# A change to a kernel

A Trainium2 kernel in raw Bass. Each change is traced through the code before it is run; then its result is given, and at the end why.

## The inputs

From the reference program:

~~~python
kernel_name = 'mk_gps_d1_gnn_r8_6ba634'
~~~

The reference program's inputs, by name, type and shape:

~~~text
x: float32 [6250, 256]
src: int32 [200000]
dst: int32 [200000]
L0_gnn_W_l: float32 [256, 256]
L0_gnn_b_l: float32 [256]
L0_gnn_W_r: float32 [256, 256]
L0_gnn_W_ln: float32 [256, 256]
L0_mix_w_qkv: float32 [256, 768]
L0_mix_b_qkv: float32 [768]
L0_mix_kln_g: float32 [32]
L0_mix_kln_b: float32 [32]
L0_mix_vln_g: float32 [32]
L0_mix_vln_b: float32 [32]
L0_mix_w1: float32 [256, 256]
L0_mix_b1: float32 [256]
L0_mix_w2: float32 [256, 256]
L0_mix_b2: float32 [256]
L0_ffn_Wr: float32 [256, 8]
L0_ffn_W1s: float32 [256, 1024]
L0_ffn_b1s: float32 [1024]
L0_ffn_W2s: float32 [1024, 256]
L0_ffn_b2s: float32 [256]
L0_ffn_W1p: float32 [8, 256, 1024]
L0_ffn_b1p: float32 [8, 1024]
L0_ffn_W2p: float32 [8, 1024, 256]
L0_ffn_b2p: float32 [8, 256]
~~~

## The kernel

This version passes the check below. Parts that the changes do not touch are left out, as marked.

~~~python
import concourse.bass as bass
from concourse import mybir
from contextlib import ExitStack
F32 = mybir.dt.float32
I32 = mybir.dt.int32
U32 = mybir.dt.uint32
ALU = mybir.AluOpType
ACT = mybir.ActivationFunctionType
AX = mybir.AxisListType.X
RMAX = bass.bass_isa.ReduceOp.max
IND = bass.IndirectOffsetOnAxis
ds = bass.ds
P = 128
NODES, D = 6250, 256
EDGES = 200000
NT = -(-NODES // P)
NP = NT * P
KD = D // P
NKV = NT + NT % 2
U = 4
RING = 4
NI = -(-EDGES // (P * U * RING))
NG = NI * RING
HEADS, HC = 8, 32
NH2 = 2 * HEADS
F = 1024
KF = F // P
E, TOPK = 8, 2
STEPS = NT * TOPK + E
AHEAD = 2
# ... lines 31 to 39 stand in the diff
        self.done = eng.alloc_register("own_done")
        eng.reg_mov(self.done, 0)
    def step(self, ins, constant_wait=False):
        ins.then_inc(self.sem, 1)
        self.eng.reg_add(self.done, self.done, 1)
        if constant_wait:
            self.eng.wait_ge(*self.ready)
        self.eng.wait_ge(self.sem, self.done)
def gps_layer(nc, x, idx, dst, wl, bl, wr, wln, wkv, bkv, wq, bq, kvg, kvb, w1, b1, w2, b2, wrt,
# ... lines 49 to 51 left out
    with ctx:
        def sb(name, shape, dt=F32):
            return ctx.enter_context(nc.sbuf_tensor(name, shape, dt))
# ... lines 55 to 58 left out
        xn_d = nc.dram_tensor("xn_d", [NKV * P, D], F32, kind="Internal").ap()
        xf_d = nc.dram_tensor("xf_d", [PADROWS, D], F32, kind="Internal").ap()
        slot_d = nc.dram_tensor("slot_d", [SLOTS, 2], I32, kind="Internal").ap()
        id_s = sb("id_s", [P, P])
        triu_s = sb("triu_s", [P, P])
        ones_s = sb("ones_s", [P, P])
        zero_s = sb("zero_s", [P, D])
        valid_s = sb("valid_s", [P, NKV])
        iota_s = sb("iota_s", [P, P])
        tcol_s = sb("tcol_s", [P, NT + 1])
# ... lines 69 to 71 left out
        wln_s = sb("wln_s", [P, KD, D])
        bl_s = sb("bl_s", [P, KD])
# ... lines 74 to 81 left out
        w2_s = sb("w2_s", [P, KD, D])
        b2_s = sb("b2_s", [P, D])
        wrt_s = sb("wrt_s", [P, KD, E])
        w1s_s = sb("w1s_s", [P, KD, F])
        b1s_s = sb("b1s_s", [P, KF])
        w2s_s = sb("w2s_s", [P, KF, D])
        b2s_s = sb("b2s_s", [P, D])
# ... lines 89 to 95 stand in the diff
        x_s = region[:, 0:NT * D].rearrange("p (t d) -> p t d", d=D)
        w2p_s = region[:, :].rearrange("p (e j d) -> p e j d", e=E, d=D)
        late = sb("late", [P, NT * RW])
        agg_s = late[:, :].rearrange("p (t d) -> p t d", d=RW)
        dst_s = sb("dst_s", [P, (NG + 1) * U], I32)
        idx_s = [sb(f"idx_s{b}", [P, U], I32) for b in range(RING)]
        ring = [sb(f"ring{b}", [P, U, RW]) for b in range(RING)]
# ... lines 103 to 108 stand in the diff
        xg_s, yg_s, gb2_s = ([late[:, after + (2 * i + h) * D:][:, 0:D] for h in range(2)] for i in range(3))
        after += 6 * D
        b2p_s = late[:, after:after + E * D].rearrange("p (e d) -> p e d", d=D)
        b1p_s = late[:, after + E * D:after + E * (D + KF)].rearrange("p (e j) -> p e j", j=KF)
        after += E * (D + KF)
# ... lines 114 to 120 left out
        flat = work[:, :, :].rearrange("p a b -> p (a b)")
        ext_s, extr_s = flat[:, 0:2 * NS], flat[:, 2 * NS:4 * NS]
        cen_s, sq_s, kvn_s, kvh_s = (work[:, i, :] for i in range(4))
        hid_s = work[:, 0:2, :].rearrange("p a (b c) -> p (a b) c", c=P)
        t1_s, t2_s, t3_s, t4_s = (work[:, 2 + i // 2, i % 2 * D:(i % 2 + 1) * D] for i in range(4))
        xt_s = sb("xt_s", [P, 4, P])
# ... lines 127 to 132 stand in the diff
        mv_s = sb("mv_s", [P, XCH, 2])
        ve_s = sb("ve_s", [P, NH2])
        sd_s = sb("sd_s", [P, NH2])
        rs_s = sb("rs_s", [P, NH2])
        hm_s = sb("hm_s", [P, NH2])
        c_s = sb("c_s", [P, 2])
        rt_s = sb("rt_s", [P, 8, E])
        ri_s = sb("ri_s", [P, E], U32)
        oh_s = sb("oh_s", [P, TOPK, E])
        ohp_s = sb("ohp_s", [P, TOPK, E])
        sel_s = sb("sel_s", [P, E])
        base_s = sb("base_s", [P, E])
        rv_s = sb("rv_s", [P, 16])
        posi_s = sb("posi_s", [P, TOPK], I32)
        pay_s = sb("pay_s", [P, TOPK, 2], I32)
# ... lines 148 to 151 left out
        p_t = pb("p_t", [P, 4, P])
        p_a = pb("p_a", [P, 4, P])
        p_agg1 = pb("p_agg1", [P, 512])
        p_c = pb("p_c", [P, 2, D])
        p_h = [pb(f"p_h{i}", [P, 4, P]) for i in range(2)]
        p_y = pb("p_y", [P, 2, D])
# ... lines 158 to 171 stand in the diff
        block = ctx.enter_context(nc.Block())
        def rows(ap, t, n=P):
            return ap[ds(t * n, n), :]
        loads = [(id_s[:, :], ident), (triu_s[:, :], triu), (valid_s[:, :], valid), (iota_s[:, :], iota),
                 (tcol_s[:, :], tcol), (eoff_s[:, :], eoff), (dst_s[:, :], dst), (wl_s[:, :, :], wl),
# ... lines 177 to 183 left out
        def _(sp):
# ... lines 185 to 193 left out
            sp.wait_ge(S["const"], 3)
            sp.dma_start(xf_d[NP:PADROWS, :], zero_s[:, :]).then_inc(S["xfst"], 16)
            sp.dma_start(out[NP:NP + P // 2, :], zero_s[0:P // 2, :]).then_inc(S["ost"], 16)
            sp.dma_start(xn_d[NT * P:NKV * P, :], zero_s[:, :]).then_inc(S["wts"], 16)
            sp.wait_ge(S["xnst"], 16 * (NT // XCH))
            sp.dma_start(w2p_s, w2p.rearrange("e (j p) d -> p e j d", p=P)).then_inc(S["w2p"], 16)
            def load_idx(b, it):
                sp.dma_start(idx_s[b][:, :], idx[ds(RING * it + b, 1), :, :].squeeze(0)).then_inc(S[f"idx{b}"], 16)
            def next_idx(b, it):
                for u in range(U):
                    sp.wait_ge(s_row[b][u], 16 * it + 16)
                load_idx(b, it + 1)
            def load_kvx(h, it):
                sp.dma_start(kvx_s[h][:, :], rows(xn_d, 2 * it + h)).then_inc(S[f"kvx{h}"], 16)
            for b in range(RING):
# ... lines 209 to 233 stand in the diff
            def load_w1p(h, s):
                e = sp.value_load(tabi_s[0:1, 0, ds(s, 1)], min_val=0, max_val=E - 1)
                sp.dma_start(w1p_s[h][:, :, :], w1p[ds(e, 1), :, :].squeeze(0).rearrange("(k p) f -> p k f", p=P)
                             ).then_inc(S[f"w1p{h}"], 16)
            def load_slots(h, s):
                o = sp.value_load(tabi_s[0:1, 1, ds(s, 1)], min_val=0, max_val=SLOTS - P)
                sp.dma_start(slots_s[:, ds(s, 1), :].squeeze(1), slot_d[ds(o, P), :]).then_inc(S[f"slots{h}"], 16)
# ... lines 241 to 247 left out
            with sp.Fori(0, STEPS // 2) as it:
                for h in range(2):
# ... lines 250 to 254 left out
                    with sp.If_lt(flag, 1):
                        sp.wait_ge(S["yh"], s * KF + KF)
                        load_w1p(h, s + AHEAD)
                    with sp.Else():
                        sp.wait_ge(S["yh"], s * KF + KF)
                        sp.dma_start(tick_s[h], w1p[0, 0:1, 0:KF]).then_inc(S[f"w1p{h}"], 16)
# ... lines 261 to 263 left out
        @block.gpsimd
        def _(pool):
            nc.gpsimd.memset(ones_s[:, :], 1.0).then_inc(S["const"], 1)
            nc.gpsimd.memset(zero_s[:, :], 0.0).then_inc(S["const"], 1)
# ... lines 268 to 275 stand in the diff
                               ).then_inc(S["scat"], 16)
# ... lines 277 to 307 stand in the diff
                pool.indirect_dma_start(out=xg_s[h][:, :], out_offset=None, in_=xf_d,
                                        in_offset=IND(ap=gtok_s[h][:, 0:1], axis=0)).then_inc(S[f"xg{h}"], 16)
            for h in range(2):
                pool.wait_ge(S[f"gtok{h}"], 1)
# ... lines 312 to 318 left out
            with pool.Fori(0, STEPS // 2) as it:
                for h in range(2):
                    pool.wait_ge(S["const"], 3)
# ... lines 322 to 324 left out
                    pool.wait_ge(S["const"], 3)
# ... lines 326 to 337 left out
        def _(act):
            for n in ("kvtc", "sq"):
                act.sem_inc(S[n], 1)
            with act.Fori(0, NT // XCH) as c:
                act.wait_ge(S["ve"], c + 1)
                nc.scalar.activation(sd_s[:, 0:XCH], ve_s[:, 0:XCH], ACT.Sqrt).then_inc(S["sd"], 1)
                act.wait_ge(S["xn"], c + 1)
                act.dma_start(xn_d[ds(c * (XCH * P), XCH * P), :].rearrange("(t p) d -> p t d", p=P),
                              x_s[:, ds(c * XCH, XCH), :]).then_inc(S["xnst"], 16)
            with act.Fori(0, NKV) as m:
                act.wait_ge(S["kvt"], m + 2)
                act.wait_ge(S["proj"], m + 1)
                nc.scalar.activation(xt_s[:, 0:2, :], p_t[:, 0:2, :], ACT.Copy).then_inc(S["kvtc"], 1)
                act.wait_ge(S["cen"], m + 2)
                nc.scalar.activation(sq_s[:, :], cen_s[:, :], ACT.Square).then_inc(S["sq"], 1)
                act.wait_ge(S["ve"], m + NT // XCH + 1)
# ... lines 354 to 387 stand in the diff
                nc.scalar.activation(yxt_s[h], p_t[:, 0:KD, :], ACT.Copy).then_inc(S["ytc"], 1)
            copy_xt(0, 0)
            with act.Fori(0, STEPS // 2) as it:
                for h in range(2):
                    s = 2 * it + h
                    act.wait_ge(S[f"bias{h}"], it + 1)
                    for j in range(KF):
                        act.wait_ge(S["yh"], s * KF + j + 1)
                        nc.scalar.activation(hid_s[:, j, :], p_h[j % 2][:, 0, :], ACT.Gelu,
                                             bias=b1_h[h][:, j:j + 1]).then_inc(S["ygl"], 1)
                        if j == KF // 2:
                            copy_xt(s + 1, 1 - h)
        @block.vector
# ... lines 401 to 407 stand in the diff
                dve.wait_ge(S["xin"], 16 * c + 16)
                for j in range(XCH):
                    i = V.bn_stats(st_s[:, j, :], x_s[:, ds(c * XCH + j, 1), :])
                own.step(i, True)
# ... lines 412 to 414 left out
                V.tensor_scalar(ve_s[:, 0:XCH], mv_s[:, :, 1:2].squeeze(2), EPS, None, ALU.add).then_inc(S["ve"], 1)
# ... lines 416 to 422 left out
            own.step(V.tensor_reduce(ext_s[:, 0:NS], dst_s[:, :].rearrange("p (g u) -> p g u", u=U), AX, ALU.max))
            own.step(V.tensor_reduce(ext_s[:, NS:], dst_s[:, :].rearrange("p (g u) -> p g u", u=U), AX, ALU.min))
            V.tensor_scalar(ext_s[:, NS:], ext_s[:, NS:], -1.0, None, ALU.mult).then_inc(S["ext"], 1)
            dve.wait_ge(S["extr"], 1)
            own.step(V.tensor_copy(tile_i[0:1, 0:NS], extr_s[0:1, 0:NS]))
# ... lines 428 to 436 stand in the diff
                    scalar=tcol_s[:, ds(t, 1)], in1=iota_s[:, :].unsqueeze(1).to_broadcast([P, U, P]),
                    op0=ALU.subtract, op1=ALU.is_equal)
            def add(b, t):
                a = agg_s[:, ds(t, 1), :]
                return V.tensor_tensor(a, a, p_agg[b % 2].unsqueeze(1), ALU.add)
            lo_r, hi_r = dve.alloc_register("lo_dve"), dve.alloc_register("hi_dve")
            def prepare(g, b):
                hi = dve.value_load(span_s[0:1, ds(g, 1)], min_val=0, max_val=NT - 1)
                lo = dve.value_load(span_s[0:1, ds(g + NS, 1)], min_val=0, max_val=NT - 1)
                dve.reg_mov(lo_r, lo)
                dve.reg_mov(hi_r, hi)
                with dve.If_lt(lo_r, hi_r):
                    with dve.Fori(lo, hi) as t:
                        t = dve.snap(t, min_val=0, max_val=NT - 1)
                        hot(g, b, t).then_inc(S["xoneh"], 1)
                        dve.wait_ge(S["const"], 3)
                        dve.wait_ge(S["xpass"], xq)
                        own.step(add(b, t))
                        dve.reg_add(xq, xq, 1)
                hot(g, b, hi).then_inc(S["oneh"], 1)
            def finish(g, b):
                hi = dve.value_load(span_s[0:1, ds(g, 1)], min_val=0, max_val=NT - 1)
                dve.wait_ge(S["const"], 3)
                dve.wait_ge(S["pass_"], g + RING + 1)
                dve.wait_ge(S["added"], g + 1)
                add(b, hi).then_inc(S["added"], 1)
            def center(m):
# ... lines 464 to 467 left out
                V.tensor_tensor(cen_s[:, :].rearrange("p (g c) -> p g c", c=HC), kv3,
                                hm_s[:, :].unsqueeze(2).to_broadcast([P, NH2, HC]), ALU.subtract).then_inc(S["cen"], 1)
                dve.wait_ge(S["sq"], m + 2)
                V.tensor_reduce(ve_s[:, :], sq_s[:, :].rearrange("p (g c) -> p g c", c=HC), AX, ALU.add
                                ).then_inc(S["ssq"], 1)
                dve.wait_ge(S["ssq"], m + 2)
                V.tensor_scalar(ve_s[:, :], ve_s[:, :], 1.0 / HC, EPS, ALU.mult, ALU.add).then_inc(S["ve"], 1)
            def scale(m):
                dve.wait_ge(S["sd"], m + NT // XCH + 1)
# ... lines 477 to 500 left out
            dve.wait_ge(S["kvs"], NKV + 2)
# ... lines 502 to 508 left out
            for c, a in enumerate((mean_s, t1_s)):
                o = 1 - c
                last = V.tensor_copy(a[:, o * P:(o + 1) * P], at[:, c, o * P:(o + 1) * P])
                last = V.tensor_tensor(a[:, c * P:(c + 1) * P], at[:, c, c * P:(c + 1) * P], id_s[:, :], ALU.add)
            last.then_inc(S["atc"], 1)
# ... lines 514 to 539 stand in the diff
                V.tensor_scalar(ve_s[:, 0:1], mv_s[:, 0, 1:2], EPS, None, ALU.add).then_inc(S["ve2"], 1)
                dve.wait_ge(S["sd2"], p + 1)
                own.step(V.reciprocal(rs_s[:, 0:1], sd_s[:, 0:1]))
# ... lines 543 to 578 stand in the diff
            own.step(V.tensor_copy(ntf_s[:, 1, :], nti_s[:, 1, :]))
            own.step(V.memset(ntf_s[:, 2, :], 1.0))
            own.step(V.tensor_tensor_scan(out=ntf_s[:, 3, :], data0=ntf_s[:, 2, :], data1=ntf_s[:, 1, :],
                                          initial=0.0, op0=ALU.mult, op1=ALU.add))
# ... lines 583 to 595 left out
            V.scalar_tensor_tensor(out=tabi_s[:, 1, :], in0=tabf_s[:, 0, :], scalar=float(NP),
                                   in1=tabf_s[:, 2, :], op0=ALU.mult, op1=ALU.add).then_inc(S["tab"], 1)
            def tokens(h, s):
                V.tensor_copy(gtok_s[h][:, :], slots_s[:, ds(s, 1), 0:1].squeeze(1)).then_inc(S[f"gtok{h}"], 1)
            def biases(h, s):
# ... lines 601 to 604 left out
                V.tensor_copy(b1_h[h][:, :], b1p_s[:, ds(e, 1), :].squeeze(1)).then_inc(S[f"bias{h}"], 1)
            dve.wait_ge(S["tab"], 1)
# ... lines 607 to 613 left out
            with dve.Fori(0, STEPS // 2) as it:
                for h in range(2):
                    s = 2 * it + h
                    dve.wait_ge(S["const"], 3)
# ... lines 618 to 620 left out
                    dve.wait_ge(S["const"], 3)
# ... lines 622 to 624 left out
                    V.scalar_tensor_tensor(out=yg_s[h][:, :], in0=y_bank[h], scalar=gate_s[h][:, :], in1=gb2_s[h],
                                           op0=ALU.mult, op1=ALU.add).then_inc(S[f"yg{h}"], 1)
                    dve.wait_ge(S["const"], 3)
                    dve.wait_ge(S[f"yg{h}"], it + 2)
                    biases(h, s + AHEAD)
        @block.tensor
        def _(pe):
# ... lines 632 to 638 stand in the diff
            xq = pe.alloc_register("extra_pe")
            pe.reg_mov(xq, 1)
            lo_r, hi_r = pe.alloc_register("lo_pe"), pe.alloc_register("hi_pe")
            def sums(b):
# ... lines 643 to 645 left out
            def aggregate(it, b):
                g = RING * it + b
                hi = pe.value_load(span_s[0:1, ds(g, 1)], min_val=0, max_val=NT - 1)
                lo = pe.value_load(span_s[0:1, ds(g + NS, 1)], min_val=0, max_val=NT - 1)
                pe.reg_mov(lo_r, lo)
                pe.reg_mov(hi_r, hi)
                for u in range(U):
                    pe.wait_ge(s_row[b][u], 16 * it + 16)
                with pe.If_lt(lo_r, hi_r):
                    with pe.Fori(lo, hi):
                        pe.wait_ge(S["const"], 3)
                        pe.wait_ge(S["xoneh"], xq)
                        sums(b).then_inc(S["xpass"], 1)
                        pe.reg_add(xq, xq, 1)
                pe.wait_ge(S["oneh"], g + 1)
                sums(b).then_inc(S["pass_"], 1)
            def transpose(to, of):
                return nc.tensor.transpose(to, of, id_s[:, :])
            def project(m, h, it):
# ... lines 665 to 670 left out
                pe.wait_ge(S["cen"], m + 1)
                for k in range(KD):
                    mm(p_kv, xt_s[:, k, :], wkv_s[:, k, :], start=k == 0, stop=False)
                mm(p_kv, ones_s[0:1, :], bkv_s[:, :], start=False, stop=True).then_inc(S["proj"], 1)
# ... lines 675 to 714 left out
                       start=k == 0, stop=k == KD - 1)
            pe.wait_ge(S["bqc"], 1)
            for c in range(KD):
                for k in range(KD):
# ... lines 719 to 741 stand in the diff
                        mm(p_a[:, j, :], wl_s[:, k, j * P:(j + 1) * P], xt_s[:, 2 + k, :], start=k == 0, stop=False)
                    for k in range(KD):
                        m = mm(p_a[:, j, :], wr_s[:, k, j * P:(j + 1) * P], xt_s[:, k, :], start=False, stop=k == KD - 1)
                m.then_inc(S["sage"], 1)
                pe.wait_ge(S["gl"], p * KF + 1)
                for j in range(KD):
                    for k in range(KD):
# ... lines 749 to 790 stand in the diff
                pe.wait_ge(S[f"xg{h}"], 16 * n)
                for k in range(KD):
                    m = transpose(p_t[:, k, :], xg_s[h][:, k * P:(k + 1) * P])
                m.then_inc(S["yt"], 1)
            def up(s, h, j):
                pe.wait_ge(S["ygl"], s * KF + j + 1)
                for k in range(KD):
                    m = mm(p_h[j % 2][:, 0, :], w1p_s[h][:, k, j * P:(j + 1) * P], yxt_s[h][:, k, :],
                           start=k == 0, stop=k == KD - 1)
                m.then_inc(S["yh"], 1)
# ... lines 801 to 807 left out
            with pe.Fori(0, STEPS // 2) as it:
                for h in range(2):
# ... lines 810 to 812 left out
                    for j in range(KF):
                        pe.wait_ge(S["ygl"], s * KF + j + 3)
# ... lines 815 to 829 left out
def kernel(**inputs):
# ... lines 831 to 848 left out
    slot0 = np.zeros((SLOTS, 2), np.int32)
# ... lines 850 to 888 left out
~~~

## The check

Each version is built for the chip and then run in the instruction-level simulator with its race detector on. The run must end, and the outputs must be finite and agree with the reference within bounds. A version can fail by a data race, a semaphore race, a deadlock, NaN or inf, wrong values, a read of memory that it has not written, or a refusal by the build. The simulator fills memory that was never written with NaN and refuses most reads of bytes that still belong to an earlier tile. The race detector takes semaphore waits and drains, with what follows from them, as order. Queue order serves between TensorE's matmuls and transposes, except in the row-tile case below; on another engine it does not order a compute instruction's write after an earlier compute instruction's read, whatever the distance. It also counts as data races, when nothing orders them, two engines on one PSUM bank and 32-partition quadrant, reads included; two matmuls from different row tiles of one tiling mode into one bank and quadrant; and two Pool instructions in which different Q7 cores both read or both write the same 16 partitions, the cores being counted from each operand's start partition. A wait on an engine's compute instruction covers its earlier compute instructions. Most reads of SBUF or PSUM bytes last written under another tensor's name are refused, padding included.

## Change 1, to the kernel above

~~~diff
--- before.py
+++ after.py
@@ -31,9 +31,30 @@
 LISTED = 2 * AHEAD
 PADROWS = NP + P
 SLOTS = (E - 1) * NP + (STEPS + LISTED - NT) * P
+assert SLOTS % (2 * P) == 0
 EPS = 1e-5
 XCH = 7
 RW = D + 2
+def node_steps(eng, dn_s, step, plain):
+    p_r, dn_r = eng.alloc_register("tile"), eng.alloc_register("touched")
+    eng.reg_mov(p_r, 0)
+    def both(it):
+        with eng.If_lt(p_r, 1):
+            step(0, it, second=False)
+        with eng.Else():
+            step(eng.snap(p_r, min_val=1, max_val=NT - 1), it)
+        eng.reg_add(p_r, p_r, 1)
+    with eng.Fori(NKV // 2, NI) as it:
+        dn = eng.value_load(dn_s[0:1, ds(it, 1)], min_val=0, max_val=NT - 1)
+        eng.reg_mov(dn_r, dn)
+        with eng.If_lt(p_r, dn_r):
+            both(it)
+        with eng.Else():
+            plain(it)
+    p = eng.snap(p_r, min_val=0, max_val=NT - 1)
+    with eng.Fori(p, NT):
+        both(None)
+    step(NT, None, first=False)
 class Own:
     def __init__(self, eng, sem, ready):
         self.eng, self.sem, self.ready = eng, sem, ready
@@ -89,7 +110,6 @@
         rows4 = sb("rows4", [P, 4, D])
         xr_s, x2_s, xf_s, o_s = (rows4[:, i, :] for i in range(4))
         hmask_s, wq_s = rows4[:, 0:2, :], rows4[:, 2:4, :]
-        kv_s = sb("kv_s", [P, KD, D])
         m1_s = sb("m1_s", [P, KD, D])
         c1_s = sb("c1_s", [P, KD])
         region = sb("region", [P, E * KF * D])
@@ -103,6 +123,7 @@
         onehot = sb("onehot", [P, 2, U, P])
         NS = NG + 1
         span_s = sb("span_s", [1, 2 * NS], I32)
+        dn_s = sb("dn_s", [1, NI], I32)
         tile_i = onehot[0:1, :, :, :].rearrange("p a b c -> p (a b c)")[:, 0:2 * NS].bitcast(I32)
         w1p_s = [late[:, h * KD * F:(h + 1) * KD * F].rearrange("p (k f) -> p k f", f=F) for h in range(2)]
         after = 2 * KD * F
@@ -127,6 +148,7 @@
         xft_s = sb("xft_s", [P, KD, P])
         yxt_s = (xft_s[:, :, :], xt_s[:, 0:KD, :])
         act_s = sb("act_s", [P, 4, P])
+        kv_s = act_s[:, :, :].rearrange("p (c a) b -> p c (a b)", c=KD)
         xnr_s = sb("xnr_s", [P, D])
         mean_s = sb("mean_s", [P, D])
         st_s = sb("st_s", [P, XCH, 6])
@@ -158,14 +180,14 @@
         p_kv = p_a[:, :, :].rearrange("p a b -> p (a b)")
         kvx_s = (xnr_s, mean_s)
         p_agg = (p_agg0[:, 0:RW], p_agg1[:, 0:RW])
-        p_gnn = p_a[:, 2:4, :].rearrange("p a b -> p (a b)")
+        p_mix, p_gnn = (p_a[:, i:i + 2, :].rearrange("p a b -> p (a b)") for i in (0, 2))
         y_bank = (p_y[:, 0, :], p_agg1[:, 0:D])
         _unused = ()
         names = """wts const xin xn xnst aggz ext extr span own_dve
             idx0 idx1 idx2 idx3 oneh pass_ added xoneh xpass
             kvx0 kvx1 kvt kvtc proj cen sq ssq ve sd rsr kvh kvs kvm at atc bqk bqc m1p m1 c1p c1
             xr xnr mean tm tc sage mix1 relu g1 gnn mix2 x2 ve2 sd2 xf xfst txf xfc lg h gl y o ost
-            mx ex sel cnt pay sc tab w2p
+            mx ex sel cnt pos pay sc tab w2p
             slots0 slots1 bp w1p0 w1p1 gtok0 gtok1 bias0 bias1 xg0 xg1 yt ytc yh ygl yy yg0 yg1 scat""".split()
         S = {n: sem(f"s_{n}") for n in names}
         s_row = [[sem(f"s_row{b}_{u}") for u in range(U)] for b in range(RING)]
@@ -209,25 +231,35 @@
                 load_idx(b, 0)
             for h in range(2):
                 load_kvx(h, 0)
+            sp.wait_ge(S["span"], 2)
             with sp.Fori(0, NKV // 2 - 1) as it:
                 for b in range(RING):
                     next_idx(b, it)
                     if b % 2 == 0:
                         sp.wait_ge(S["kvt"], 2 * it + b // 2 + 2)
                         load_kvx(b // 2, it + 1)
-            with sp.Fori(NKV // 2 - 1, NI) as it:
+            with sp.Fori(NKV // 2 - 1, NKV // 2) as it:
                 for b in range(RING):
                     next_idx(b, it)
-            with sp.Fori(0, NT) as p:
-                sp.wait_ge(S["x2"], p + 1)
-                sp.dma_start(xr_s[:, :], rows(x, p)).then_inc(S["xr"], 16)
-                sp.dma_start(xnr_s[:, :], rows(xn_d, p)).then_inc(S["xnr"], 16)
-                sp.wait_ge(S["xf"], p + 1)
-                sp.dma_start(rows(xf_d, p), xf_s[:, :]).then_inc(S["xfst"], 16)
-                sp.wait_ge(S["o"], p + 2)
-                sp.dma_start(rows(out, p), o_s[:, :]).then_inc(S["ost"], 16)
+            def step(p, it, first=True, second=True):
+                if first:
+                    sp.wait_ge(S["x2"], p + 1)
+                    sp.dma_start(xr_s[:, :], rows(x, p)).then_inc(S["xr"], 16)
+                    sp.dma_start(xnr_s[:, :], rows(xn_d, p)).then_inc(S["xnr"], 16)
+                if second:
+                    sp.wait_ge(S["xf"], p)
+                    sp.dma_start(rows(xf_d, p - 1), xf_s[:, :]).then_inc(S["xfst"], 16)
+                if it is not None:
+                    plain(it)
+                if second:
+                    sp.wait_ge(S["o"], p + 1)
+                    sp.dma_start(rows(out, p - 1), o_s[:, :]).then_inc(S["ost"], 16)
+            def plain(it):
+                for b in range(RING):
+                    next_idx(b, it)
+            node_steps(sp, dn_s, step, plain)
             sp.wait_ge(S["tab"], 1)
-            sp.wait_ge(S["sc"], 16 * (2 * NT + 1))
+            sp.wait_ge(S["sc"], 16 * (2 * NT + 2))
             sp.dma_start(b1p_s, b1p.rearrange("e p j -> p e j")).then_inc(S["bp"], 16)
             sp.dma_start(b2p_s, b2p.unsqueeze(0).to_broadcast([P, E, D])).then_inc(S["bp"], 16)
             flag = sp.alloc_register("flag")
@@ -268,8 +300,10 @@
             for b in range(RING):
                 last = nc.gpsimd.memset(ring[b][:, :, D:RW], 1.0)
             last.then_inc(S["const"], 1)
-            pool.dma_start(slot_d.rearrange("(p c) w -> p (c w)", p=P), slot0.rearrange("(p c) w -> p (c w)", p=P)
-                           ).then_inc(S["sc"], 16)
+            for i in range(2):
+                half = slice(i * (SLOTS // 2), (i + 1) * (SLOTS // 2))
+                pool.dma_start(slot_d[half, :].rearrange("(p c) w -> p (c w)", p=P),
+                               slot0[half, :].rearrange("(p c) w -> p (c w)", p=P)).then_inc(S["sc"], 16)
             pool.wait_ge(S["const"], 3)
             for i in (2, 3):
                 pool.dma_start(out[NP + i * P // 4:NP + (i + 1) * P // 4, :], zero_s[0:P // 4, :]
@@ -277,31 +311,49 @@
             pool.wait_ge(S["ext"], 1)
             nc.gpsimd.partition_all_reduce(extr_s[:, :], ext_s[:, :], P, RMAX).then_inc(S["extr"], 1)
             pool.wait_ge(S["xnst"], 16 * (NT // XCH))
+            pool.wait_ge(S["span"], 2)
             turn = pool.alloc_register("turn")
             turn16 = pool.alloc_register("turn16")
             group = pool.alloc_register("group")
             pool.reg_mov(group, 1)
             pool.reg_mov(turn16, 16)
-            with pool.Fori(0, NI) as it:
+            def gather_edges(b):
+                pool.wait_ge(S["const"], 3)
+                pool.wait_ge(S[f"idx{b}"], turn16)
+                pool.wait_ge(S["pass_"], group)
+                for u in range(U):
+                    pool.indirect_dma_start(
+                        out=ring[b][:, u, 0:D], out_offset=None, in_=xn_d,
+                        in_offset=IND(ap=idx_s[b][:, u:u + 1], axis=0)).then_inc(s_row[b][u], 16)
+                pool.reg_add(group, group, 1)
+            def plain(it):
                 for b in range(RING):
-                    pool.wait_ge(S["const"], 3)
-                    pool.wait_ge(S[f"idx{b}"], turn16)
-                    pool.wait_ge(S["pass_"], group)
-                    for u in range(U):
-                        pool.indirect_dma_start(
-                            out=ring[b][:, u, 0:D], out_offset=None, in_=xn_d,
-                            in_offset=IND(ap=idx_s[b][:, u:u + 1], axis=0)).then_inc(s_row[b][u], 16)
-                    pool.reg_add(group, group, 1)
+                    gather_edges(b)
                 pool.reg_add(turn16, turn16, 16)
-            pool.wait_ge(S["sc"], 16)
-            pool.reg_mov(turn, 1)
-            with pool.Fori(0, NT) as p:
+            with pool.Fori(0, NKV // 2) as it:
+                plain(it)
+            def scatter_slots():
                 pool.wait_ge(S["const"], 3)
                 pool.wait_ge(S["pay"], turn)
                 for k in range(TOPK):
                     pool.indirect_dma_start(out=slot_d, out_offset=IND(ap=posi_s[:, k:k + 1], axis=0),
                                             in_=pay_s[:, k, :], in_offset=None).then_inc(S["sc"], 16)
+            def step(p, it, first=True, second=True):
+                for b in range(RING):
+                    if it is not None:
+                        gather_edges(b)
+                    if b == 2 and second:
+                        with pool.If_lt(turn, 2):
+                            pool.reg_add(turn, turn, 0)
+                        with pool.Else():
+                            scatter_slots()
+                if it is not None:
+                    pool.reg_add(turn16, turn16, 16)
                 pool.reg_add(turn, turn, 1)
+            pool.wait_ge(S["sc"], 32)
+            pool.reg_mov(turn, 0)
+            node_steps(pool, dn_s, step, plain)
+            scatter_slots()
             pool.wait_ge(S["xfst"], 16 * NT + 16)
             pool.wait_ge(S["ost"], 16 * NT + 16)
             def gather(h):
@@ -354,34 +406,38 @@
                 nc.scalar.activation(sd_s[:, :], ve_s[:, :], ACT.Sqrt).then_inc(S["sd"], 1)
             act.wait_ge(S["bqk"], 1)
             nc.scalar.activation(c_s[:, 0:2], p_h[1][:, 0, 0:2], ACT.Copy).then_inc(S["bqc"], 1)
-            for n in ("tc", "relu", "g1", "xfc", "gl", "ex"):
+            for n in ("tc", "relu", "g1"):
                 act.sem_inc(S[n], 1)
-            with act.Fori(0, NT) as p:
-                act.wait_ge(S["tm"], p + 1)
-                act.wait_ge(S["mix1"], p + 1)
-                nc.scalar.activation(xt_s[:, :, :], p_t[:, :, :], ACT.Copy).then_inc(S["tc"], 1)
-                act.wait_ge(S["sage"], p + 2)
-                act.wait_ge(S["mix2"], p + 1)
-                for j in range(KD):
-                    r = nc.scalar.activation(act_s[:, j, :], p_a[:, j, :], ACT.Relu, bias=bl_s[:, j:j + 1])
-                r.then_inc(S["relu"], 1)
-                act.wait_ge(S["mix1"], p + 2)
-                for j in range(KD):
-                    r = nc.scalar.activation(act_s[:, 2 + j, :], p_h[0][:, j, :], ACT.Gelu, bias=c1_s[:, j:j + 1])
-                r.then_inc(S["g1"], 1)
-                act.wait_ge(S["ve2"], p + 1)
-                nc.scalar.activation(sd_s[:, 0:1], ve_s[:, 0:1], ACT.Sqrt).then_inc(S["sd2"], 1)
-                act.wait_ge(S["txf"], p + 1)
-                act.wait_ge(S["cnt"], p + 1)
-                nc.scalar.activation(xft_s[:, :, :], p_t[:, 0:KD, :], ACT.Copy).then_inc(S["xfc"], 1)
-                act.wait_ge(S["mx"], p + 1)
-                nc.scalar.activation(rt_s[:, 0, :], p_c[:, 0, 0:E], ACT.Exp, bias=rv_s[:, 1:2],
-                                     accum_out=rv_s[:, 2:3]).then_inc(S["ex"], 1)
-                act.wait_ge(S["y"], p + 1)
-                for j in range(KF):
-                    act.wait_ge(S["h"], p * KF + j + 1)
-                    nc.scalar.activation(hid_s[:, j, :], p_h[j % 2][:, 0, :], ACT.Gelu,
-                                         bias=b1s_s[:, j:j + 1]).then_inc(S["gl"], 1)
+            act.sem_inc(S["gl"], KF + 1)
+            def step(p, it, first=True, second=True):
+                if second:
+                    act.wait_ge(S["txf"], p)
+                    act.wait_ge(S["y"], p)
+                    nc.scalar.activation(xft_s[:, :, :], p_h[1][:, 2:4, :], ACT.Copy).then_inc(S["xfc"], 1)
+                if first:
+                    act.wait_ge(S["tm"], p + 1)
+                    act.wait_ge(S["mix2"], p + 1)
+                    nc.scalar.activation(xt_s[:, :, :], p_t[:, :, :], ACT.Copy).then_inc(S["tc"], 1)
+                    act.wait_ge(S["sage"], p + 1)
+                    for j in range(KD):
+                        r = nc.scalar.activation(act_s[:, j, :], p_a[:, j, :], ACT.Relu, bias=bl_s[:, j:j + 1])
+                    r.then_inc(S["relu"], 1)
+                    act.wait_ge(S["mix1"], p + 1)
+                    for j in range(KD):
+                        r = nc.scalar.activation(act_s[:, 2 + j, :], p_h[0][:, j, :], ACT.Gelu, bias=c1_s[:, j:j + 1])
+                    r.then_inc(S["g1"], 1)
+                if second:
+                    for j in range(KF):
+                        act.wait_ge(S["h"], p * KF + j + 1)
+                        nc.scalar.activation(hid_s[:, j, :], p_h[(j + 1) % 2][:, 0, :], ACT.Gelu,
+                                             bias=b1s_s[:, j:j + 1]).then_inc(S["gl"], 1)
+                    act.wait_ge(S["mx"], p)
+                    nc.scalar.activation(rv_s[:, 1:2], rv_s[:, 0:1], ACT.Exp).then_inc(S["ex"], 1)
+                if first:
+                    act.wait_ge(S["ve2"], p + 1)
+                    nc.scalar.activation(sd_s[:, 0:1], ve_s[:, 0:1], ACT.Sqrt).then_inc(S["sd2"], 1)
+            act.wait_ge(S["span"], 2)
+            node_steps(act, dn_s, step, lambda it: None)
             act.sem_inc(S["ygl"], 2)
             def copy_xt(s, h):
                 act.wait_ge(S["yt"], s + 1)
@@ -401,7 +457,7 @@
         def _(dve):
             V = nc.vector
             own = Own(dve, S["own_dve"], (S["const"], 3))
-            for n in ("cen", "ssq", "x2", "o", "yg0", "yg1"):
+            for n in ("cen", "ssq", "x2", "o", "pos", "pay", "yg0", "yg1"):
                 dve.sem_inc(S[n], 1)
             V.memset(agg_s[:, :, :], 0.0)
             with dve.Fori(0, NT // XCH) as c:
@@ -428,9 +484,18 @@
             own.step(V.tensor_scalar(tile_i[0:1, NS:], extr_s[0:1, NS:], -1.0, None, ALU.mult))
             V.tensor_scalar(span_s[0:1, :], tile_i[0:1, :], 7, None, ALU.arith_shift_right).then_inc(S["span"], 1)
             dve.sem_inc(S["added"], 1)
+            touch, other = (flat[0:1, i * P:i * P + NI] for i in range(2))
+            dve.wait_ge(S["span"], 1)
+            own.step(V.tensor_reduce(touch, span_s[0:1, NS:NS + NG].rearrange("p (i b) -> p i b", b=RING), AX, ALU.min))
+            n = 1
+            while n < NI:
+                V.tensor_tensor(other[:, 0:NI - n], touch[:, 0:NI - n], touch[:, n:NI], ALU.min)
+                own.step(V.tensor_copy(other[:, NI - n:NI], touch[:, NI - n:NI]))
+                touch, other, n = other, touch, 2 * n
+            V.tensor_scalar(dn_s[:, :], touch, float(NT - 1), None, ALU.min).then_inc(S["span"], 1)
             xq = dve.alloc_register("extra_dve")
             dve.reg_mov(xq, 1)
-            dve.wait_ge(S["span"], 1)
+            dve.wait_ge(S["span"], 2)
             def hot(g, b, t):
                 return V.scalar_tensor_tensor(
                     out=onehot[:, b % 2, :, :], in0=dst_s[:, ds(g * U, U)].unsqueeze(2).to_broadcast([P, U, P]),
@@ -514,26 +579,58 @@
             dve.wait_ge(S["m1"], 1)
             V.tensor_copy(m1_s[:, :, :], p_h[0][:, :, :].rearrange("p (c a) b -> p c (a b)", c=2))
             V.tensor_tensor(c1_s[:, :], p_h[1][:, 1, 0:2], b1_s[:, :], ALU.add).then_inc(S["c1"], 1)
-            with dve.Fori(NKV // 2, NI) as it:
-                for b in range(RING):
-                    prepare(RING * it + b + 1, b + 1)
-                    finish(RING * it + b, b)
-            dve.wait_ge(S["added"], NG + 1)
-            with dve.Fori(0, NT) as p:
+            def mean(p, it):
+                dve.wait_ge(S["added"], NG + 1 if it is None else RING * it + 1)
                 own.step(V.tensor_scalar(c_s[:, 0:1], agg_s[:, ds(p, 1), D:D + 1].squeeze(1), 1.0, None, ALU.max))
                 own.step(V.reciprocal(c_s[:, 1:2], c_s[:, 0:1]))
                 V.tensor_scalar(mean_s[:, :], agg_s[:, ds(p, 1), 0:D].squeeze(1), c_s[:, 1:2], None, ALU.mult
                                 ).then_inc(S["mean"], 1)
+            def choose(p):
+                dve.wait_ge(S["lg"], p)
+                own.step(V.tensor_copy(rt_s[:, 1, :], p_c[:, 0, 0:E]), True)
+                own.step(V.max(rt_s[:, 2, :], rt_s[:, 1, :]), True)
+                own.step(V.max_index(ri_s[:, :], rt_s[:, 2, :], rt_s[:, 1, :]))
+                dve.wait_ge(S["ex"], p)
+                V.tensor_tensor(rv_s[:, 0:1], rt_s[:, 2, 1:2], rt_s[:, 2, 0:1], ALU.subtract).then_inc(S["mx"], 1)
+                own.step(V.tensor_copy(rv_s[:, 6:8], ri_s[:, 0:2]))
+                own.step(V.tensor_tensor(oh_s[:, :, :], iota_s[:, 0:E].unsqueeze(1).to_broadcast([P, TOPK, E]),
+                                         rv_s[:, 6:8].unsqueeze(2).to_broadcast([P, TOPK, E]), ALU.is_equal))
+                V.tensor_tensor(sel_s[:, :], oh_s[:, 0, :], oh_s[:, 1, :], ALU.add).then_inc(S["sel"], 1)
+            def position(p):
+                dve.wait_ge(S["cnt"], p)
+                own.step(V.tensor_tensor(rt_s[:, 3, :], p_c[:, 0, E:2 * E], base_s[:, :], ALU.add))
+                V.tensor_tensor(base_s[:, :], p_c[:, 0, 2 * E:3 * E], base_s[:, :], ALU.add).then_inc(S["pos"], 1)
+                own.step(V.tensor_tensor(ohp_s[:, :, :], oh_s[:, :, :],
+                                         rt_s[:, 3, :].unsqueeze(1).to_broadcast([P, TOPK, E]), ALU.mult))
+                own.step(V.tensor_reduce(rv_s[:, 8:10], ohp_s[:, :, :], AX, ALU.add))
+            def payload(p):
+                dve.wait_ge(S["ex"], p + 1)
+                own.step(V.tensor_scalar(rv_s[:, 4:5], rv_s[:, 1:2], 1.0, None, ALU.add))
+                own.step(V.reciprocal(rv_s[:, 5:6], rv_s[:, 4:5]))
+                dve.wait_ge(S["sc"], 32 * p)
+                V.tensor_copy(posi_s[:, :], rv_s[:, 8:10])
+                V.tensor_scalar(pay_s[:, :, 0], tcol_s[:, NT:NT + 1].to_broadcast([P, TOPK]),
+                                tcol_s[:, ds(p - 1, 1)], None, ALU.add)
+                V.tensor_copy(pay_s[:, 0, 1:2].bitcast(F32), rv_s[:, 5:6])
+                V.tensor_tensor(pay_s[:, 1, 1:2].bitcast(F32), rv_s[:, 5:6], rv_s[:, 1:2], ALU.mult
+                                ).then_inc(S["pay"], 1)
+            def gnn_mix(p):
                 dve.wait_ge(S["xr"], 16 * p + 16)
                 dve.wait_ge(S["xnr"], 16 * p + 16)
-                dve.wait_ge(S["gnn"], p + 2)
+                own.step(V.tensor_tensor(t3_s[:, :], xnr_s[:, :], b2_s[:, :], ALU.add))
+                dve.wait_ge(S["mix2"], p + 2)
+                V.tensor_tensor(t4_s[:, :], p_mix, t3_s[:, :], ALU.add)
                 own.step(V.tensor_tensor(t1_s[:, :], p_gnn, xnr_s[:, :], ALU.add))
                 own.step(V.scalar_tensor_tensor(out=t2_s[:, :], in0=t1_s[:, :], scalar=0.0, in1=xr_s[:, :],
                                                 op0=ALU.max, op1=ALU.add))
-                dve.wait_ge(S["mix2"], p + 2)
-                own.step(V.tensor_tensor(t3_s[:, :], p_y[:, 0, :], xnr_s[:, :], ALU.add))
-                own.step(V.tensor_tensor(t4_s[:, :], t3_s[:, :], b2_s[:, :], ALU.add))
+            def shared_out(p):
+                own.step(V.tensor_tensor(t3_s[:, :], x2_s[:, :], b2s_s[:, :], ALU.add))
+                dve.wait_ge(S["y"], p + 1)
+                dve.wait_ge(S["ost"], 16 * p)
+                V.tensor_tensor(o_s[:, :], p_y[:, 0, :], t3_s[:, :], ALU.add).then_inc(S["o"], 1)
+            def normalise(p):
                 V.tensor_tensor(x2_s[:, :], t2_s[:, :], t4_s[:, :], ALU.add).then_inc(S["x2"], 1)
+                dve.wait_ge(S["const"], 3)
                 dve.wait_ge(S["x2"], p + 2)
                 own.step(V.bn_stats(st_s[:, 0, :], x2_s[:, :]), True)
                 own.step(V.bn_aggr(mv_s[:, 0, :], st_s[:, 0, :]))
@@ -543,36 +640,34 @@
                 dve.wait_ge(S["xfst"], 16 * p + 16)
                 V.tensor_scalar(xf_s[:, :], x2_s[:, :], mv_s[:, 0, 0:1], rs_s[:, 0:1], ALU.subtract, ALU.mult
                                 ).then_inc(S["xf"], 1)
-                dve.wait_ge(S["lg"], p + 1)
-                own.step(V.reduce_max(rv_s[:, 0:1], p_c[:, 0, 0:E], AX))
-                V.tensor_scalar(rv_s[:, 1:2], rv_s[:, 0:1], -1.0, None, ALU.mult).then_inc(S["mx"], 1)
-                dve.wait_ge(S["ex"], p + 2)
-                own.step(V.reciprocal(rv_s[:, 3:4], rv_s[:, 2:3]))
-                own.step(V.tensor_scalar(rt_s[:, 1, :], rt_s[:, 0, :], rv_s[:, 3:4], None, ALU.mult), True)
-                own.step(V.max(rt_s[:, 2, :], rt_s[:, 1, :]), True)
-                own.step(V.max_index(ri_s[:, :], rt_s[:, 2, :], rt_s[:, 1, :]))
-                own.step(V.tensor_tensor(rv_s[:, 4:5], rt_s[:, 2, 0:1], rt_s[:, 2, 1:2], ALU.add))
-                own.step(V.reciprocal(rv_s[:, 5:6], rv_s[:, 4:5]))
-                own.step(V.tensor_copy(rv_s[:, 6:8], ri_s[:, 0:2]))
-                own.step(V.tensor_tensor(oh_s[:, :, :], iota_s[:, 0:E].unsqueeze(1).to_broadcast([P, TOPK, E]),
-                                         rv_s[:, 6:8].unsqueeze(2).to_broadcast([P, TOPK, E]), ALU.is_equal))
-                V.tensor_tensor(sel_s[:, :], oh_s[:, 0, :], oh_s[:, 1, :], ALU.add).then_inc(S["sel"], 1)
-                dve.wait_ge(S["cnt"], p + 2)
-                own.step(V.tensor_tensor(rt_s[:, 3, :], p_c[:, 0, E:2 * E], base_s[:, :], ALU.add))
-                V.tensor_tensor(base_s[:, :], p_c[:, 0, 2 * E:3 * E], base_s[:, :], ALU.add)
-                own.step(V.tensor_tensor(ohp_s[:, :, :], oh_s[:, :, :],
-                                         rt_s[:, 3, :].unsqueeze(1).to_broadcast([P, TOPK, E]), ALU.mult))
-                own.step(V.tensor_reduce(rv_s[:, 8:10], ohp_s[:, :, :], AX, ALU.add))
-                dve.wait_ge(S["sc"], 32 * p + 16)
-                V.tensor_copy(posi_s[:, :], rv_s[:, 8:10])
-                V.tensor_scalar(pay_s[:, :, 0], tcol_s[:, NT:NT + 1].to_broadcast([P, TOPK]),
-                                tcol_s[:, ds(p, 1)], None, ALU.add)
-                V.tensor_scalar(pay_s[:, :, 1].bitcast(F32), rt_s[:, 2, 0:2], rv_s[:, 5:6], None, ALU.mult
-                                ).then_inc(S["pay"], 1)
-                dve.wait_ge(S["y"], p + 2)
-                dve.wait_ge(S["ost"], 16 * p + 16)
-                own.step(V.tensor_tensor(t1_s[:, :], p_y[:, 0, :], x2_s[:, :], ALU.add))
-                V.tensor_tensor(o_s[:, :], t1_s[:, :], b2s_s[:, :], ALU.add).then_inc(S["o"], 1)
+            def edges(it, b):
+                if it is not None:
+                    prepare(RING * it + b + 1, b + 1)
+                    finish(RING * it + b, b)
+            def step(p, it, first=True, second=True):
+                if first:
+                    mean(p, it)
+                edges(it, 0)
+                if second:
+                    choose(p)
+                edges(it, 1)
+                edges(it, 2)
+                if second:
+                    position(p)
+                if first:
+                    gnn_mix(p)
+                if second:
+                    shared_out(p)
+                if first:
+                    normalise(p)
+                edges(it, 3)
+                if second:
+                    payload(p)
+            def plain(it):
+                for b in range(RING):
+                    edges(it, b)
+            dve.sem_inc(S["ex"], 1)
+            node_steps(dve, dn_s, step, plain)
             own.step(V.tensor_tensor(ntf_s[:, 0, :], base_s[0:1, :], eoff_s[0:1, :], ALU.subtract))
             own.step(V.tensor_scalar(nti_s[:, 0, :], ntf_s[:, 0, :], float(P - 1), None, ALU.add))
             own.step(V.tensor_scalar(nti_s[:, 1, :], nti_s[:, 0, :], 7, None, ALU.arith_shift_right))
@@ -632,7 +727,7 @@
             mm = nc.tensor.matmul
             pe.wait_ge(S["wts"], WTS)
             pe.wait_ge(S["const"], 3)
-            pe.wait_ge(S["span"], 1)
+            pe.wait_ge(S["span"], 2)
             for n in ("kvt", "proj", "kvs"):
                 pe.sem_inc(S[n], 1)
             pe.sem_inc(S["pass_"], RING)
@@ -719,23 +814,34 @@
                     m = mm(p_h[1][:, 1, c:c + 1], w1_s[:, k, c * P:(c + 1) * P], c_s[:, k:k + 1],
                            start=k == 0, stop=k == KD - 1)
             m.then_inc(S["m1"], 1)
-            with pe.Fori(NKV // 2, NI) as it:
-                for b in range(RING):
-                    aggregate(it, b)
-            for n in ("mix1", "gnn", "mix2", "sage", "cnt", "y"):
+            for n in ("mix2", "y"):
                 pe.sem_inc(S[n], 1)
+            pe.sem_inc(S["h"], KF)
             pe.wait_ge(S["c1"], 1)
-            with pe.Fori(0, NT) as p:
-                pe.wait_ge(S["xnr"], 16 * p + 16)
-                pe.wait_ge(S["mean"], p + 1)
-                pe.wait_ge(S["xfc"], p + 1)
+            def transposed(p, first, second):
+                if second:
+                    pe.wait_ge(S["xf"], p)
+                    pe.wait_ge(S["gl"], p * KF + 1)
+                    for k in range(KD):
+                        m = transpose(p_h[1][:, 2 + k, :], xf_s[:, k * P:(k + 1) * P])
+                    m.then_inc(S["txf"], 1)
+                if first:
+                    pe.wait_ge(S["xnr"], 16 * p + 16)
+                    pe.wait_ge(S["mean"], p + 1)
+                    pe.wait_ge(S["tc"], p + 1)
+                    for k in range(KD):
+                        transpose(p_t[:, k, :], xnr_s[:, k * P:(k + 1) * P])
+                    for k in range(KD):
+                        m = transpose(p_t[:, 2 + k, :], mean_s[:, k * P:(k + 1) * P])
+                    m.then_inc(S["tm"], 1)
+            def logits(p):
+                pe.wait_ge(S["xfc"], p)
+                pe.wait_ge(S["pos"], p)
                 for k in range(KD):
-                    transpose(p_t[:, k, :], xnr_s[:, k * P:(k + 1) * P])
-                for k in range(KD):
-                    m = transpose(p_t[:, 2 + k, :], mean_s[:, k * P:(k + 1) * P])
-                m.then_inc(S["tm"], 1)
+                    m = mm(p_c[:, 0, 0:E], xft_s[:, k, :], wrt_s[:, k, :], start=k == 0, stop=k == KD - 1)
+                m.then_inc(S["lg"], 1)
+            def sage_and_mix(p):
                 pe.wait_ge(S["tc"], p + 2)
-                pe.wait_ge(S["relu"], p + 1)
                 pe.wait_ge(S["x2"], p + 1)
                 for j in range(KD):
                     for k in range(KD):
@@ -749,42 +855,61 @@
                         m = mm(p_h[0][:, j, :], m1_s[:, k, j * P:(j + 1) * P], xt_s[:, k, :],
                                start=k == 0, stop=k == KD - 1)
                 m.then_inc(S["mix1"], 1)
+            def gnn_and_mix(p):
                 pe.wait_ge(S["relu"], p + 2)
                 for j in range(KD):
-                    m = mm(p_gnn, act_s[:, j, :], wln_s[:, j, :], start=j == 0, stop=j == KD - 1)
-                m.then_inc(S["gnn"], 1)
+                    mm(p_gnn, act_s[:, j, :], wln_s[:, j, :], start=j == 0, stop=j == KD - 1)
                 pe.wait_ge(S["g1"], p + 2)
-                pe.wait_ge(S["o"], p + 1)
                 for j in range(KD):
-                    m = mm(p_y[:, 0, :], act_s[:, 2 + j, :], w2_s[:, j, :], start=j == 0, stop=j == KD - 1)
+                    m = mm(p_mix, act_s[:, 2 + j, :], w2_s[:, j, :], start=j == 0, stop=j == KD - 1)
                 m.then_inc(S["mix2"], 1)
-                pe.wait_ge(S["xf"], p + 1)
+            def shared_up(p, j, first=True):
+                if j == 1 and first:
+                    pe.wait_ge(S["g1"], p + 2)
+                if j >= 2:
+                    pe.wait_ge(S["gl"], p * KF + j)
                 for k in range(KD):
-                    m = transpose(p_t[:, k, :], xf_s[:, k * P:(k + 1) * P])
-                m.then_inc(S["txf"], 1)
-                pe.wait_ge(S["xfc"], p + 2)
-                for k in range(KD):
-                    m = mm(p_c[:, 0, 0:E], xft_s[:, k, :], wrt_s[:, k, :], start=k == 0, stop=k == KD - 1)
-                m.then_inc(S["lg"], 1)
-                def up(j):
-                    pe.wait_ge(S["gl"], p * KF + max(j - 1, 0) + 1)
-                    for k in range(KD):
-                        m = mm(p_h[j % 2][:, 0, :], w1s_s[:, k, j * P:(j + 1) * P], xft_s[:, k, :],
-                               start=k == 0, stop=k == KD - 1)
-                    m.then_inc(S["h"], 1)
-                def down(j):
-                    pe.wait_ge(S["gl"], p * KF + j + 2)
-                    return mm(p_y[:, 0, :], hid_s[:, j, :], w2s_s[:, j, :], start=j == 0, stop=j == KF - 1)
-                up(0)
-                up(1)
+                    m = mm(p_h[(j + 1) % 2][:, 0, :], w1s_s[:, k, j * P:(j + 1) * P], xft_s[:, k, :],
+                           start=k == 0, stop=k == KD - 1)
+                m.then_inc(S["h"], 1)
+            def shared_down(p, j):
+                pe.wait_ge(S["gl"], p * KF + j + 2)
+                m = mm(p_y[:, 0, :], hid_s[:, j, :], w2s_s[:, j, :], start=j == 0, stop=j == KF - 1)
+                if j == KF - 1:
+                    m.then_inc(S["y"], 1)
+            def step(p, it, first=True, second=True):
+                def edges(b):
+                    if it is not None:
+                        aggregate(it, b)
+                edges(0)
+                transposed(p, first, second)
+                edges(1)
+                if second:
+                    logits(p)
+                if first:
+                    sage_and_mix(p)
+                if second:
+                    shared_up(p, 0)
+                    shared_up(p, 1, first)
+                edges(2)
+                if second:
+                    pe.wait_ge(S["o"], p)
                 for j in range(KF):
-                    m = down(j)
-                    if j + 2 < KF:
-                        up(j + 2)
-                m.then_inc(S["y"], 1)
-                pe.wait_ge(S["sel"], p + 1)
-                mm(p_c[:, 0, E:2 * E], triu_s[:, :], sel_s[:, :], start=True, stop=True)
-                mm(p_c[:, 0, 2 * E:3 * E], ones_s[:, :], sel_s[:, :], start=True, stop=True).then_inc(S["cnt"], 1)
+                    if second:
+                        shared_down(p, j)
+                        if j + 2 < KF:
+                            shared_up(p, j + 2)
+                    if j == 2 and first:
+                        gnn_and_mix(p)
+                    if j == 4 and second:
+                        pe.wait_ge(S["sel"], p)
+                        mm(p_c[:, 0, E:2 * E], triu_s[:, :], sel_s[:, :], start=True, stop=True)
+                        mm(p_c[:, 0, 2 * E:3 * E], ones_s[:, :], sel_s[:, :], start=True, stop=True).then_inc(S["cnt"], 1)
+                edges(3)
+            def plain(it):
+                for b in range(RING):
+                    aggregate(it, b)
+            node_steps(pe, dn_s, step, plain)
             pe.wait_ge(S["w2p"], 16)
             pe.wait_ge(S["tab"], 1)
             def transposes(s, h, n):
~~~

### Trace

1. Hunks, in order.
 - `node_steps`: a shared runtime schedule of node steps among edge iterations, reading `dn_s`.
 - Buffers: `kv_s` becomes a view of `act_s`; `dn_s` [1,NI] int32 is new; `p_mix` is `p_a[:, 0:2]`; semaphore `pos` is new.
 - SP: waits `span` 2, the edge-only loop ends at NKV//2, then step/plain.
 - Pool: `slot0` load in two halves, gathers per group, scatters inside steps.
 - ACT: reordered step; `xft_s` from `p_h[1][:, 2:4]`; `gl` starts at KF+1.
 - DVE: suffix minimum into `dn_s`; mean, choose, position, payload, gnn_mix, shared_out, normalise.
 - PE: transposed, logits, sage_and_mix, gnn_and_mix, shared_up/down, mixed with aggregate.

2. Constants. NT=49, NKV=50, KF=8, NI = ceil(200000/2048) = 98, NG=392, NS=393. `touch` is columns 0..97 of `flat`, `other` is 128..225, both over old `ext_s` columns. Pool read those in the all-reduce, and `dve.wait_ge(S["extr"], 1)` precedes. Doubling with n = 1, 2, 4 .. 64 gives suffix minima, because `touch[:, NI-n:NI]` already reaches the end. Each round ends in `own.step`, which also covers the tensor_tensor ahead of it. `dn_s` is written before `span` reaches 2, and SP, Pool, ACT, DVE and PE all wait for 2. These reads are of written bytes.

3. Does every engine take the same number of steps? Each starts p_r at 0, reads the same dn, adds one per `both`, and finishes with `Fori(p, NT)` and step(NT). Yes. Is tile p complete when p < dn[it]? `mean` waits `added` >= RING*it+1, where the initial 1 plus RING*it finishes is exact. The prepared group RING*it has its extra adds at tiles >= lo >= dn > p. Complete.

4. `sc` and `pay`. Two half loads give 32 and Pool waits for 32. Payload at p=1 waits 32 and brings `pay` to 2. Pool has turn=1 in step 1 and skips; in step 2 it waits pay>=2 and scatters tile 0, `sc` 64, which payload(2) waits for. Step 49 scatters tile 47 and the trailing `scatter_slots` tile 48 with turn=50. The total is 32+32*49 = 16*(2*49+2), SP's final wait. Exact.

5. `gl`, `h`, `y`, `o`. `gl` starts at 9; after step p it is 9+8p. `transposed(p)` waits 8p+1, all of step p-1. `shared_up` j waits 8p+j, gelus 0..j-2; `shared_down` waits 8p+j+2, gelus 0..j. `h` starts at 8 and ACT waits 8p+j+1. `y` starts at 1, so ACT at step 2 waits for 2, step 1's last down. `o` at step 2 waits for 2, shared_out(1). No cycle appears: the waits point to earlier places in the step.

6. PSUM banks. `p_h[1]`: transposes into 2:4, ACT copy, then `xfc`>=p in logits before shared_up(0). `p_h[0]`: `g1`>=p+2 stands before shared_up(1), and step 49 was already covered by `g1` in step 48. `p_a`: relu wait before `p_gnn`, `x2`>=p+1 before the next sage; x2 is incremented after both DVE reads. `p_c`: `pos`>=p before logits, and `sel`>=p before the counts, with DVE's read of the logits ahead of sel. These are ordered, and start flags fall only on finished groups in a bank.

7. `kv_s` over `act_s`: ACT's first Relu write waits `sage`>=1, which PE issues after its wait for `c1`, hence after the kv products. The alias holds. `xf_s`: normalise(p) overwrites it after choose waited `lg`>=p, which follows PE's transposes, and after `xfst` 16p+16. Ordered.

8. SP's first node step. SP now leaves its edge-only loops after it=24, and `node_steps` begins at it=25. For destination-sorted edges, dn[25] covers groups from 100 of 392, about tile 12 if the destinations were spread evenly, so `If_lt(p_r, dn_r)` is taken with p=0. Then `sp.wait_ge(S["x2"], 1)` is met by what? By `for n in ("cen", "ssq", "x2", ...): dve.sem_inc(S[n], 1)` at the very start of the DVE program. So this wait holds nothing, and `sp.dma_start(xr_s[:, :], rows(x, p))` goes out, followed by the `xnr_s` load.

9. What do those bytes hold? `xr_s` is `rows4[:, 0, :]` and `hmask_s` is `rows4[:, 0:2, :]`, so the load overwrites the first half of the head mask. The mask's use lies in left-out lines 502-508, by its name and the `kvm` semaphore, behind `dve.wait_ge(S["kvs"], NKV + 2)`: after all 50 kv tiles. The exact reader is not printed. `xnr_s` is also `kvx_s[0]`, holding tile m=48.

10. Could SP's earlier waits imply that these reads are over? The last is `next_idx(3, 24)`, on `s_row[3][u]` >= 16*24+16, the gathers of group 99. Pool issues them once `pass_` >= 100; with the initial RING=4 this means 96 aggregates, groups 0..95. Those belong to PE iterations 0 to 23. The kv tiles of iteration 24 and the `kvs` reduction come later. SP's last `kvt` wait, at it=23, b=2, is for 2*23+1+2 = 49, so tile 47 is transposed; nothing asks for tile 48 or 49. `span` 2 was reached long before.

11. How did the removed loop order this? `with sp.Fori(NKV // 2 - 1, NI)` ran next_idx through it=97, whose gathers need aggregates up to group 387. PE ran those in its own `Fori(NKV // 2, NI)`, after the `bqc` and m1 products, hence after DVE's mask product. The removed lines carried the ordering, and the new early step keeps only `x2`, already satisfied.

12. Is DVE's side safe by its own waits? gnn_mix waits `xr` 16 before reading xr_s, but the mask read stands far earlier and waits for nothing from SP's step 0 row load. Nor does SP wait for `kvm`, `at`, `c1` or `kvt` 51. The DMA write and the DVE read are unordered both ways.

13. Weighing. Counts, PSUM sharing, the slot scatter and the step schedule close. The open place is step 0's row load into `rows4[:, 0]`, over the mask, and into `kvx_s[0]`, neither ordered after its last reader. A detector should report this before any value comparison; wrong values would be only a consequence. The reservation is that the mask's reading line is left out. The forecast is a data race.

Verdict before the run: it fails with a data race (chance of passing: 14 in 100).

### Result

The version failed with a data race.

~~~text
RaceCondition: Single-core race (core 0)
WRITE(xnr_s) without proper synchronization with prior op READ(xnr_s) which is PE instruction #733, but this WRITE is only synchronized with PE instructions through #726. The current op is SDMA packets on HWDGE queue of SP (qSPDynamicHW) engines 0,1,2,3,4,5,6,7,8,9,10,11,12,13,14,15 (#193 on engine 0).
Prior Instruction I-4445 :  PE Matmult wait:S[s_kvtc]>=R[PE_tmp_4442] out=[dt.float32@p_t_set:[[512, 128], [1, 128]]] in=[dt.float32@id_s_set:[[128, 128], [1, 128]], dt.float32@xnr_s_set:[[256, 128], [1, 128]]] start_tensor_calc=True stop_tensor_calc=True is_transpose=True tile_size=(128, 128) tile_position=(0, 0) 
Current Instruction I-241 :  SP DMACopy out=[dt.float32@xnr_s_set:[[256, 128], [1, 256]]] in=[dt.float32@xn_d_set:[[256, 128], [1, 256]]] queue=qSPDynamicHW mode=Copy oob_is_err=True cce_op=AluOpType.bypass single_packet=False ant_dge_precooked=True  update:S[s_xnr]+=16
~~~

## Trying a fix

Steps 8 to 11 found this: I-241 is the first `xnr_s` load, I-4445 a PE transpose reading it as `kvx_s[0]`. SP needs order after that read and DVE's mask read; `c1` at 1 follows `m1` and covers both, `xr_s` included.

~~~diff
--- before.py
+++ after.py
@@ -258,4 +258,5 @@
                 for b in range(RING):
                     next_idx(b, it)
+            sp.wait_ge(S["c1"], 1)
             node_steps(sp, dn_s, step, plain)
             sp.wait_ge(S["tab"], 1)
~~~

DVE raises `c1` after its earlier mask work and after waiting for PE's `m1`, so both row loads follow the last old readers. The wait cannot close a cycle on the printed lines: SP has by then issued kv tiles 48 and 49 and the index loads for iteration 25, while `c1` needs edge groups only through iteration 24. The remaining risk is a second fault in the reordered node steps that this race hid. Chance of passing: 77 in 100.

The patched version passed the check.

The run confirms that the patched version passes the check; it was not run on a chip. The one wait cures the `xnr_s` race. It gives up any overlap of SP's step 0 row loads, and of the index loads behind them, with the work before `c1`. That the wait covers the mask read is a guess at left-out lines. A wait for `kvt` 51 would cover the kv transposes but, if the mask is read where step 9 supposes, not the mask read.

## Why change 1 failed

The rule that decides is the check's demand for semaphore order between a DMA write and an engine's earlier read. A wait already met by a `sem_inc` at the very start of its engine's program gives none.

In the passing kernel SP's index loop to `NI` protected these loads: its last gathers needed aggregates that PE issued after the kv work.

The Trainium skill's big-picture page calls unsynced concurrent access a real hazard, so a chip could transpose overwritten rows (not run).

The trace in hindsight. The forecast was right. Steps 8 to 10 decided it: the pre-met `x2` wait, the alias of `xnr_s` with `kvx_s[0]`, and the counts 49 and 100, which recount correctly. Step 9 led with the head mask, whose reader stands in left-out lines; the message names the `xnr_s` pair instead, the trace's second place. The mask overlap is neither shown nor refuted by the message; in the patched version the `c1` wait likely orders it too. "About tile 12" in step 8 was an estimate. The pass agrees with the closings of steps 2 to 7 in the simulator, without testing each alone.

To carry over. When a loop is cut short and later work moves up behind it, recount what the remaining waits imply for every alias of each buffer the moved DMA writes; a wait met by a `sem_inc` at the very start of its engine's program orders nothing on the first trip.
